# A change to a kernel

A Trainium2 kernel in raw Bass. Each change is traced through the code before it is run; then its result is given, and at the end why.

## The inputs

From the reference program:

~~~python
kernel_name = 'mk_conv_seq_d2_conv_nhwc512_r4_3c9ce2'
~~~

The reference program's inputs, by name, type and shape:

~~~text
x: float32 [4, 32, 32, 128]
L0_conv_attn_mask: float32 [16, 64, 64]
L0_conv_norm1_g: float32 [128]
L0_conv_norm1_b: float32 [128]
L0_conv_qkv_w: float32 [384, 128]
L0_conv_qkv_b: float32 [384]
L0_conv_proj_w: float32 [128, 128]
L0_conv_proj_b: float32 [128]
L0_conv_norm2_g: float32 [128]
L0_conv_norm2_b: float32 [128]
L0_conv_fc1_w: float32 [1024, 128]
L0_conv_fc1_b: float32 [1024]
L0_conv_fc2_w: float32 [128, 512]
L0_conv_fc2_b: float32 [128]
L1_conv_Wq: float32 [128, 16]
L1_conv_bq: float32 [16]
L1_conv_Wk: float32 [128, 16]
L1_conv_bk: float32 [16]
L1_conv_Wv: float32 [128, 128]
L1_conv_bv: float32 [128]
L1_conv_gamma: float32 [1]
~~~

## The kernel

This version passes the check below. Parts that the changes do not touch are left out, as marked.

~~~python
from contextlib import ExitStack
import concourse.bass as bass
import numpy as np
from concourse import mybir
F32 = mybir.dt.float32
F16 = mybir.dt.float16
BF16 = mybir.dt.bfloat16
ALU = mybir.AluOpType
ACT = mybir.ActivationFunctionType
AX = mybir.AxisListType
B, H, W, DIM = 4, 32, 32, 128
WIN, SHIFT = 8, 4
HEADS, HD = 16, 8
NWIN = (H // WIN) * (W // WIN)
WTOK = WIN * WIN
PAIRS = NWIN * B // 2
TOK = B * H * W
CHUNK = 512
CHUNKS = TOK // CHUNK
TPC = CHUNK // 128
HIDDEN = 4 * DIM
HBLK = HIDDEN // 128
CQK = DIM // 8
# ... lines 24 to 26 left out
WSCALE = 64.0
MSCALE = 256.0
VSCALE = 16.0
# ... lines 30 to 32 left out
BUFS = 4
def at(start, size):
    return bass.ds(start, size)
def build(nc, t):
    ctx = ExitStack()
    with ctx:
        def sb(name, shape, dt=F32):
            return ctx.enter_context(nc.sbuf_tensor(name, shape, dt))
        def sem(name):
            return ctx.enter_context(nc.semaphore(name))
# ... lines 43 to 52 left out
        ident = sb("ident", [128, 128])
        ident16 = sb("ident16", [128, 128], F16)
        identb = sb("identb", [128, 128], BF16)
        proj_w = sb("proj_w", [128, DIM])
        proj_ws = sb("proj_ws", [128, DIM])
        proj_w16 = sb("proj_w16", [128, 2, DIM], F16)
        proj_b = sb("proj_b", [128, DIM])
        fc1_w = sb("fc1_w", [128, 2 * HIDDEN])
        fc1_w16 = sb("fc1_w16", [128, 2, 2 * HIDDEN], F16)
        fc1_b = sb("fc1_b", [128, 2 * HBLK])
        fc1_bias = sb("fc1_bias", [128, 2 * HBLK])
        fc2_w = sb("fc2_w", [128, HBLK, DIM])
# ... lines 65 to 70 left out
        ln_const = sb("ln_const", [128, 3, TPC])
        mask_max = sb("mask_max", [128, 1])
        mask_any = sb("mask_any", [128, 1])
        x_all = sb("x_all", [128, PAIRS, DIM])
# ... lines 75 to 90 left out
        mask_f = until_mlp.enter_context(nc.sbuf_tensor("mask_f", [128, 2, NWIN, WTOK], F32))
        mask16 = until_mlp.enter_context(nc.sbuf_tensor("mask16", [128, 3, 2, NWIN, WTOK], BF16))
        xn_all = until_mlp.enter_context(nc.sbuf_tensor("xn_all", [128, PAIRS, 2, 128], F16))
        v_hi = until_mlp.enter_context(nc.sbuf_tensor("v_hi", [128, 2, HP, 2, 2, HD + 1], F16))
        v_lo = until_mlp.enter_context(nc.sbuf_tensor("v_lo", [128, 2, HP, 2, 2, HD + 1], F16))
        q_rows = until_mlp.enter_context(nc.sbuf_tensor("q_rows", [128, BUFS, HEADS, ROWS], F16))
        k_rows = until_mlp.enter_context(nc.sbuf_tensor("k_rows", [128, 2, HEADS, ROWS], F16))
# ... lines 98 to 103 stand in the diff
        rest_loaded = sem("rest_loaded")
        x_loaded = [sem(f"x_loaded{c}") for c in range(CHUNKS)]
# ... lines 106 to 113 left out
        qkv_b_ready = sem("qkv_b_ready")
        proj_w_scaled = sem("proj_w_scaled")
# ... lines 116 to 122 stand in the diff
        mask_summed = sem("mask_summed")
        mask_known = sem("mask_known")
# ... lines 125 to 130 left out
        ln_stats = sem("ln_stats")
        ln_pool = sem("ln_pool")
# ... lines 133 to 139 stand in the diff
        v_done = sem("v_done")
        rope_done = sem("rope_done")
# ... lines 142 to 161 left out
        norm_done = sem("norm_done")
        def wait(eng, s, value):
# ... lines 164 to 170 stand in the diff
        a_lo = sem("a_lo")
        a_turned = sem("a_turned")
# ... lines 173 to 195 left out
        def mlp_pool(pool):
            def rstd_of(c, u):
                pool.wait_ge(l2_stats, c * 2 + 2)
                wait(pool, l2_norm, c - 1)
                pool.tensor_tensor(veps2[:, u, :], mv2[:, u, :, 1], ln_const[:, 1, :], ALU.add).then_inc(l2_pool, 1)
                pool.tensor_tensor(nmean2[:, u, :], mv2[:, u, :, 0], ln_const[:, 2, :], ALU.mult).then_inc(l2_pool, 1)
                pool.wait_ge(l2_pool, c * 3 + 2)
                pool.tensor_tensor(rstd2[:, u, :], veps2[:, u, :], ln_const[:, 0, :], ALU.pow).then_inc(l2_pool, 1)
                pool.wait_ge(l2_pool, c * 3 + 3)
                pool.tensor_tensor(nmr2[:, u, :], nmean2[:, u, :], rstd2[:, u, :], ALU.mult).then_inc(l2_rstd, 1)
            def low_of_a(c, u):
# ... lines 207 to 209 left out
                pool.tensor_tensor(al[:, u].rearrange("p t d -> p (t d)"),
                                   a_all[:, at(c * TPC, TPC)].rearrange("p t e h d -> p (t e h d)"),
                                   ah[:, u].rearrange("p t d -> p (t d)"), ALU.subtract).then_inc(a_lo, 1)
            def residual(c, u):
                pool.wait_ge(rest_loaded, REST_LOADS)
                wait(pool, x1_ready, c - 1)
                pool.tensor_tensor(xb[:, u], x_all[:, at(c * TPC, TPC)],
                                   proj_b[:].unsqueeze(1).broadcast_to([128, TPC, DIM]), ALU.add).then_inc(xb_ready, 1)
            def body(c, u):
                if in_range(c, 0):
                    rstd_of(c, u)
                if in_range(c, -1):
                    low_of_a(c + 1, 1 - u)
                if in_range(c, -1):
                    residual(c + 1, 1 - u)
            def early(left):
# ... lines 226 to 229 left out
                if left == 1:
                    rstd_of(0, 0)
                    pool.wait_ge(fc1_w_hi, 1)
                    pool.tensor_tensor(fc1_w16[:, 1, :], w_scaled[:], fc1_w16[:, 0, :], ALU.subtract).then_inc(fc1_w_lo, 1)
# ... lines 234 to 246 left out
        def mlp_pe(pe):
# ... lines 248 to 291 left out
            def body(c, u):
                v = 1 - u
                if in_range(c, 0):
                    project(c, u)
                if in_range(c, 1):
                    for k in range(HBLK):
                        fc1(c - 1, v, k)
                        if 1 <= k < HBLK - 1:
                            fc2(c - 1, k - 1)
                if in_range(c, -1):
                    turn_a_waits(c + 1)
                if in_range(c, 1):
                    fc2(c - 1, HBLK - 2)
                if in_range(c, -1):
                    turn_a(v)
                if in_range(c, 0):
                    turn_y(c, u)
                if in_range(c, 1):
                    fc2(c - 1, HBLK - 1)
                    for k in range(TPC):
                        last = pe.matmul(ps[:, OUT_BANK, 128 * k:128 * k + 128], x1[:, v, k, :], ident[:],
                                         start=False, stop=True, skip_group_check=True)
                    last.then_inc(mlp_done, 1)
# ... lines 315 to 330 left out
        def mlp_dve(dve):
# ... lines 332 to 373 left out
            def body(c, u):
                if in_range(c, 0):
                    residual_sum(c, u)
                if in_range(c, 1):
                    hidden(c - 1, 0)
                if in_range(c, 0):
                    statistics(c, u)
                if in_range(c, 1):
                    hidden(c - 1, 1)
                if in_range(c, 0):
                    normalise(c, u)
                if in_range(c, 1):
                    hidden(c - 1, 2)
                    hidden(c - 1, 3)
                if in_range(c, -1):
                    turned_a(c + 1, 1 - u)
                if in_range(c, 0):
                    turned_y(c, u)
# ... lines 392 to 410 left out
        def mlp_act(act):
            def gate(b, k):
                act.wait_ge(gate_done, b * HBLK + k + 1)
                wait(act, h_done, b * HBLK + k - 1)
                act.activation(sg[:, k % 2, :], ps[:, GATE_BANK[k % 2], :], ACT.Silu,
                               bias=fc1_bias[:, HBLK + k:HBLK + k + 1], scale=1.0 / WSCALE).then_inc(silu_done, 1)
            def high_of_a(c, u):
                act.wait_ge(norm_done, min(c * TPC + TPC, PAIRS) if isinstance(c, int) else PAIRS)
# ... lines 419 to 423 left out
            def high_of_y(c, u):
                act.wait_ge(l2_turned, c + 1)
                act.activation(y_t[:, u, 0, :], ps[:, YT_BANK, :], ACT.Copy).then_inc(l2_hi, 1)
            def body(c, u):
                if in_range(c, 2):
                    act.wait_ge(mlp_done, c - 1)
                    act.activation(x2_all[:, :, at(c * 2 - 4, 2), :],
                                   ps[:, OUT_BANK, :].rearrange("p (w b q) -> p b w q", w=2, b=B),
                                   ACT.Identity, bias=cols[:, 0:1], scale=1.0).then_inc(x2_done, 1)
                if in_range(c, 1):
                    gate(c - 1, 0)
                    gate(c - 1, 1)
                if in_range(c, -1):
                    high_of_a(c + 1, 1 - u)
                if in_range(c, 1):
                    gate(c - 1, 2)
                    gate(c - 1, 3)
                if in_range(c, 0):
                    high_of_y(c, u)
            def early(left):
# ... lines 444 to 449 left out
                if left == 2:
                    act.wait_ge(fc1_w_scaled, 1)
                    act.activation(fc1_w16[:, 0, :], w_scaled[:], ACT.Copy).then_inc(fc1_w_hi, 1)
                if left == 1:
                    high_of_a(1, 1)
                    act.activation(fc2_ws[:].rearrange("p k d -> p (k d)"), fc2_w[:].rearrange("p k d -> p (k d)"),
                                   ACT.Copy, scale=1.0 / WSCALE).then_inc(fc2_w_ready, 1)
# ... lines 457 to 459 left out
        with ExitStack() as st:
            def tmp(name, shape, dt=F32):
                return st.enter_context(nc.sbuf_tensor(name, shape, dt))
            stats = tmp("stats", [128, CHUNKS, TPC, 6])
            mv = tmp("mv", [128, CHUNKS, TPC, 2])
            veps = tmp("veps", [128, CHUNKS, TPC])
            rstd = tmp("rstd", [128, CHUNKS, TPC])
# ... lines 467 to 475 stand in the diff
            rot = tmp("rot", [128, 2, 2, HEADS, HD])
            qk_t = tmp("qk_t", [128, 2, 2, 4, 128], F16)
            q_t2 = tmp("q_t2", [128, 2, 4, 128], F16)
            e_buf = tmp("e_buf", [128, 2, HEADS, WTOK])
# ... lines 480 to 482 left out
            S_BANK, ST_BANK, QKV_BANK, T1_BANK, T2_BANK, PV_BANK = 0, 2, 4, 5, 6, 7
            qkv_ps = ps[:, QKV_BANK, :]
            mx_ps = ps[:, S_BANK, 0:HEADS]
            v_ps = ps[:, T2_BANK, 256:256 + DIM]
            t1_ps = ps[:, T1_BANK, :].bitcast(F16).rearrange("p (a c q) -> p a c q", a=2, c=4)
            t2_ps = ps[:, T2_BANK, 0:256].bitcast(F16).rearrange("p (c q) -> p c q", c=4)
# ... lines 489 to 520 stand in the diff
            @block.sync
            def _(sp):
# ... lines 523 to 528 stand in the diff
                sp.wait_ge(keys_set, 1)
                def body(n, it, r):
                    if valid(n, -1):
                        sp.wait_ge(qt_ready, n + 2)
                        for j in range(4):
                            rows = slice(ROWS * j, ROWS * j + ROWS)
                            sp.dma_start(k_t[rows, (r + 1) % BUFS, j], qk_t[rows, (r + 1) % 2, 1]).then_inc(kz_ready[(r + 1) % 2], 16)
                steps(sp, body, nothing)
# ... lines 537 to 556 stand in the diff
                pe.wait_ge(v_set, 4)
                pe.wait_ge(rows_set, 4)
                def project(out, i, cols):
                    for n, (xs, ws) in enumerate(((0, 0), (0, 1), (1, 0))):
# ... lines 561 to 589 left out
                def turn(out, rows):
                    for c in range(4):
                        last = pe.transpose(out[:, c, :], rows[:, 4 * c:4 * c + 4, :].rearrange("p h r -> p (h r)"),
                                            ident16[:])
                    return last
                def body(n, it, r, parts):
                    u = r % 2
                    v = 1 - u
                    if valid(n, -2):
# ... lines 599 to 604 stand in the diff
                        turn(t1_ps[:, 0], q_rows[:, (r + 1) % BUFS])
                        turn(t1_ps[:, 1], k_rows[:, v]).then_inc(t1_done, 1)
                    if valid(n, 0):
# ... lines 608 to 617 stand in the diff
                        pe.wait_ge(ln_ready, CHUNKS)
                        for hp in range(HP):
                            out = pv_ps[:, hp].rearrange("p e r d -> p (e r d)")
                            for k, (p, w) in enumerate(((p_hi, v_hi), (p_hi, v_lo), (p_lo, v_hi))):
                                last = pe.matmul(out, p[:, v, 2 * hp:2 * hp + 2, :].rearrange("p h q -> p (h q)"),
                                                 w[:, v, hp].rearrange("p e r d -> p (e r d)"),
                                                 start=(k == 0 and hp == 0), stop=(k == 2), skip_group_check=True)
                        last.then_inc(pv_done, 1)
                    if valid(n, 1):
                        wait(pe, vlo_done, n - 1)
                        wait(pe, q2_ready, n)
                        project(v_ps, n - 1, slice(2 * DIM, 3 * DIM)).then_inc(v_done, 1)
                    if valid(n, 0):
# ... lines 631 to 651 stand in the diff
                    dve.memset(rows.bitcast(F32), 0.0).then_inc(rows_set, 1)
                dve.wait_ge(rows_set, 3)
                dve.memset(k_rows[:, :, :, MAXROW:MAXROW + 2], MSCALE).then_inc(rows_set, 1)
                def ln_stats_of(c):
                    dve.wait_ge(x_loaded[c], 16)
                    for k in range(TPC):
                        last = dve.bn_stats(stats[:, c, k, :], x_all[:, TPC * c + k, :])
                    last.then_inc(ln_stats, 1)
                    dve.wait_ge(ln_stats, 2 * c + 1)
                    for k in range(TPC):
                        last = dve.bn_aggr(mv[:, c, k, :], stats[:, c, k, :])
# ... lines 663 to 706 stand in the diff
                    v = 1 - u
                    if valid(n, -2):
                        dve.wait_ge(qk_done, n + 3)
                        wait(dve, r_done, n + 1)
                        x = qkv_ps[:, 0:2 * DIM].rearrange("p (a h d) -> p a h d", a=2, h=HEADS)
                        for dst, k in ((ta, 0), (tb, 1)):
# ... lines 713 to 721 stand in the diff
                            rows = slice(64 * e, 64 * e + 64)
                            last = dve.tensor_tensor(
                                v_lo[rows, u, :, e, :, 0:HD], v_ps[rows, :].rearrange("p (h r d) -> p h r d", r=2, d=HD),
                                v_hi[rows, u, :, e, :, 0:HD], ALU.subtract)
                        last.then_inc(vlo_done, 1)
                    if valid(n, 0):
                        dve.wait_ge(s_done, n + 1)
                        dve.tensor_reduce(mx_ps, ps[:, S_BANK:S_BANK + 2, :].rearrange("p b (h k) -> p (b h) k", h=8),
                                          AX.X, ALU.max).then_inc(max_done, 1)
# ... lines 731 to 733 left out
                        dve.tensor_scalar(hi, mx_ps, -1.0 / MSCALE, None, ALU.mult).then_inc(mhi_done, 1)
# ... lines 735 to 740 stand in the diff
                        dve.reciprocal(rec[:, v], pv_ps[:, :, :, 0, HD]).then_inc(rec_done, 1)
                        dve.wait_ge(rec_done, n - 2)
                        for r in range(2):
                            rows = slice(64 * r, 64 * r + 64)
                            last = dve.tensor_tensor(
                                a_all[rows, at(i, 1)].rearrange("p a e h d -> p h (a e) d"),
# ... lines 747 to 795 stand in the diff
                    if valid(n, -2):
                        act.wait_ge(r_done, n + 3)
                        copy(q_rows[:, (r + 2) % BUFS, :, 0:16].rearrange("p h (r d) -> p h r d", r=2),
                             rot[:, u, 0].unsqueeze(2).broadcast_to([128, HEADS, 2, HD]))
# ... lines 800 to 810 stand in the diff
                    if valid(n, 1):
                        act.wait_ge(v_done, n)
                        wait(act, pv_done, n - 2)
                        for e in range(2):
                            rows = slice(64 * e, 64 * e + 64)
                            last = copy(v_hi[rows, v, :, e, :, 0:HD],
                                        v_ps[rows, :].rearrange("p (h r d) -> p h r d", r=2, d=HD))
# ... lines 818 to 824 stand in the diff
                                                   (v_hi[0:64, :, :, 0, :, HD:HD + 1], WSCALE),
                                                   (v_hi[64:128, :, :, 1, :, HD:HD + 1], WSCALE))):
                    if k >= 1:
                        pool.wait_ge(v_set, k)
# ... lines 829 to 835 stand in the diff
                    pool.tensor_tensor(nmean[:, c, :], mv[:, c, :, 0], ln_const[:, 2, :], ALU.mult).then_inc(ln_pool, 1)
                    pool.wait_ge(ln_pool, 3 * c + 2)
# ... lines 838 to 882 stand in the diff
                    k = (r + 2) % BUFS
                    if valid(n, -2):
                        pool.wait_ge(rope_done, n + 3)
                        wait(pool, lo_done, n + 2)
                        pool.tensor_tensor(
                            rot[:, u].rearrange("p a h (s d) -> p (a h) s d", s=2),
                            ta[:, u].rearrange("p a h (s d) -> p (a h) s d", s=2),
                            tb[:, u].rearrange("p a h (s d) -> p (a h) s d", s=2)[:, :, ::-1, :], ALU.add)\
                            .then_inc(r_done, 1)
                    if valid(n, 2):
                        pool.wait_ge(phi_done, n - 1)
                        pool.tensor_tensor(p_lo[:, u], e_buf[:, u], p_hi[:, u], ALU.subtract).then_inc(plo_done, 1)
                    if valid(n, -2):
                        pool.wait_ge(hi_done, n + 3)
                        pool.tensor_tensor(q_rows[:, k, :, 16:24], rot[:, u, 0], q_rows[:, k, :, 0:8], ALU.subtract)
# ... lines 898 to 904 stand in the diff
        hid = sb("hid", [128, 2, CHUNK])
        mh = sb("mh", [128, 2, BT, 128], F16)
        mconst = sb("mconst", [128, 128], F16)
        val = sb("val", [128, 2, 2, BT, DIM + 4], F16)
        def mlp_steps(eng, body, pads=lambda: None):
# ... lines 910 to 964 left out
        with ExitStack() as st:
            def tmp(name, shape, dt=F32):
                return st.enter_context(nc.sbuf_tensor(name, shape, dt))
# ... lines 968 to 983 left out
            def two(bank):
# ... lines 985 to 997 left out
            def wait_low(eng, key):
                if by_vector(key):
                    eng.wait_ge(el_last, (key - TILES + BT) // 2 + 1)
                elif key >= 0:
                    eng.wait_ge(el_done, key + 1 - max(0, key - TILES + BT + 1) // 2)
            def other_half(eng, b, h, side):
                eng.wait_ge(fg_ready, fg_count(b, h))
                part = slice(512 * h, 512 * h + 512)
                rows, other = slice(64 * side, 64 * side + 64), slice(64 - 64 * side, 128 - 64 * side)
                eng.dma_start(yr[rows, b % 3, part], xr[other, b % 3, part]).then_inc(y_ready[b % 3], 16)
# ... lines 1008 to 1016 left out
            def _(pe):
# ... lines 1018 to 1029 left out
                def turn_x(b, h):
                    four_tiles(b, h, AUX, ident[:]).then_inc(xt_done, 1)
# ... lines 1032 to 1094 left out
                pe.wait_ge(x2_done, CHUNKS // 2)
                pe.wait_ge(at_ready, CHUNKS)
                project_fg(0, 0)
                pe.wait_ge(h_done, CHUNKS * HBLK)
                project_fg(1, 0)
                pe.wait_ge(x2_done, CHUNKS)
                pe.wait_ge(x1_ready, CHUNKS)
                project_fg(0, 1)
                project_fg(1, 1)
                pe.wait_ge(silu_done, CHUNKS * HBLK)
# ... lines 1105 to 1154 left out
            def _(dve):
# ... lines 1156 to 1159 left out
                def rows_of(b, h):
# ... lines 1161 to 1164 left out
                    dve.scalar_tensor_tensor(out=xr[:, b % 3, 512 * h:512 * h + 512], in0=ps[:, fg_bank(b, h), :],
                                             scalar=fg_b[:, 0:1], in1=fgh[:, count % 2, :], op0=ALU.add,
                                             op1=ALU.subtract).then_inc(fg_ready, 1)
                def low_values(b, h):
                    dve.wait_ge(v4_hi, 2 * b + h + 1)
                    dve.scalar_tensor_tensor(out=val[:, b % 2, 1, 4 * h:4 * h + 4, 0:DIM],
                                             in0=ps[:, v_bank(b, h), :].rearrange("p (n d) -> p n d", n=4),
                                             scalar=VSCALE, in1=val[:, b % 2, 0, 4 * h:4 * h + 4, 0:DIM],
                                             op0=ALU.mult, op1=ALU.subtract).then_inc(v4_ready, 1)
# ... lines 1174 to 1185 left out
                def maximum(k):
                    b, n = k // BT, k % BT
                    dve.wait_ge(s4_done, k + 1)
                    dve.tensor_reduce(mx[:, k:k + 1], two(s_bank(k)), AX.X, ALU.max, negate=True).then_inc(max4_done, 1)
# ... lines 1190 to 1200 left out
                def maxima_turned(b):
# ... lines 1202 to 1204 left out
                    dve.tensor_copy(mrows[:, b % 2, :], ps[:, AUX, :].bitcast(F16)).then_inc(mrow_ready, 1)
# ... lines 1206 to 1236 left out
                for T in range(TILES + LAG):
# ... lines 1238 to 1251 left out
                    if b < B:
                        if by_vector(T):
                            dve.wait_ge(eh_done, T + 1)
                            wait(dve, pv4_done, T - H_BUFS + 1)
                            dve.tensor_tensor(el[:, T % H_BUFS, :], e4[:, T % E_BUFS, :], eh[:, T % H_BUFS, :],
                                              ALU.subtract).then_inc(el_last, 1)
# ... lines 1258 to 1261 left out
            def _(act):
                act.wait_ge(pads_set, 10)
                def high_rows(b, h):
# ... lines 1265 to 1267 left out
                    act.activation(fgh[:, count % 2, :], ps[:, fg_bank(b, h), :], ACT.Identity, bias=fg_bm[:],
                                   scale=fg_b[:, 1:2]).then_inc(fg_hi, 1)
                def high_values(b, h):
                    act.wait_ge(v4_done, 2 * b + h + 1)
                    wait(act, pv4_done, (b - 1) * BT)
                    act.activation(val[:, b % 2, 0, 4 * h:4 * h + 4, 0:DIM],
                                   ps[:, v_bank(b, h), :].rearrange("p (n d) -> p n d", n=4), ACT.Copy,
                                   scale=VSCALE).then_inc(v4_hi, 1)
# ... lines 1276 to 1283 left out
                for T in range(TILES):
# ... lines 1285 to 1287 left out
                    act.activation(e4[:, T % E_BUFS, :], two(ST4), ACT.Exp).then_inc(exp4_done, 1)
# ... lines 1289 to 1294 left out
                    act.activation(eh[:, T % H_BUFS, :], e4[:, T % E_BUFS, :], ACT.Copy).then_inc(eh_done, 1)
            @block.gpsimd
            def _(pool):
                for T in range(TILES):
                    if not by_vector(T):
                        pool.wait_ge(eh_done, T + 1)
                        wait(pool, pv4_done, T - H_BUFS + 1)
                        pool.tensor_tensor(el[:, T % H_BUFS, :], e4[:, T % E_BUFS, :], eh[:, T % H_BUFS, :],
                                           ALU.subtract).then_inc(el_done, 1)
            @block.sync
            def _(sp):
                def store(b):
                    for j in range(3):
                        n = blocks(j)
                        sp.wait_ge(o_ready, 3 * b + j + 1)
# ... lines 1310 to 1341 left out
def kernel(**inputs):
# ... lines 1343 to 1356 left out
    mask = L0("attn_mask")
    both = np.stack([mask.transpose(1, 0, 2), mask.transpose(2, 0, 1)], 1)
    fc1_b = L0("fc1_b").reshape(2 * HBLK, 128).T
    low = np.repeat(np.array([0, 0, 1, 1, 0, 1, 0, 1], np.float32), CQK)
# ... lines 1361 to 1396 left out
~~~

## The check

Each version is built for the chip and then run in the instruction-level simulator with its race detector on. The run must end, and the outputs must be finite and agree with the reference within bounds. A version can fail by a data race, a semaphore race, a deadlock, NaN or inf, wrong values, a read of memory that it has not written, or a refusal by the build. The simulator fills memory that was never written with NaN and refuses most reads of bytes that still belong to an earlier tile. The race detector takes semaphore waits and drains, with what follows from them, as order. Queue order serves between TensorE's matmuls and transposes, except in the row-tile case below; on another engine it does not order a compute instruction's write after an earlier compute instruction's read, whatever the distance. It also counts as data races, when nothing orders them, two engines on one PSUM bank and 32-partition quadrant, reads included; two matmuls from different row tiles of one tiling mode into one bank and quadrant; and two Pool instructions in which different Q7 cores both read or both write the same 16 partitions, the cores being counted from each operand's start partition. A wait on an engine's compute instruction covers its earlier compute instructions. Most reads of SBUF or PSUM bytes last written under another tensor's name are refused, padding included.

## Change 1, to the kernel above

~~~diff
--- before.py
+++ after.py
@@ -98,6 +98,8 @@
         k_t = until_mlp.enter_context(nc.sbuf_tensor("k_t", [128, BUFS, 4, 4, 128], F16))
         ps = ctx.enter_context(nc.psum_tensor("ps", [128, 8, 512], F32))
         const_loaded = sem("const_loaded")
+        ln_loaded = sem("ln_loaded")
+        turn_loaded = sem("turn_loaded")
         qkv_loaded = sem("qkv_loaded")
         mask_loaded = sem("mask_loaded")
         attn_loaded = sem("attn_loaded")
@@ -116,7 +118,6 @@
         proj_w_hi = sem("proj_w_hi")
         proj_w_lo = sem("proj_w_lo")
         mask_hi = sem("mask_hi")
-        mask_rest = sem("mask_rest")
         mask_mid = sem("mask_mid")
         mask_lo = sem("mask_lo")
         mask_top = sem("mask_top")
@@ -133,7 +134,6 @@
         ln_rstd = sem("ln_rstd")
         ln_norm = sem("ln_norm")
         ln_hi = sem("ln_hi")
-        ln_lo = sem("ln_lo")
         ln_turned = sem("ln_turned")
         ln_ready = sem("ln_ready")
         qk_done = sem("qk_done")
@@ -164,7 +164,7 @@
             if not isinstance(value, int) or value > 0:
                 eng.wait_ge(s, value)
         block = ctx.enter_context(nc.Block())
-        REST = ((fc1_w, "fc1_w"), (fc1_b, "fc1_b"), (fc2_w, "fc2_w"), (ident, "ident"), (proj_b, "proj_b"),
+        REST = ((fc1_w, "fc1_w"), (fc1_b, "fc1_b"), (fc2_w, "fc2_w"), (proj_b, "proj_b"),
                 (cols, "cols"), (fg_w, "fg_w"), (fg_b, "fg_b"), (wv, "wv"), (bv, "bv"))
         REST_LOADS = 16 * len(REST)
         a_hi = sem("a_hi")
@@ -467,9 +467,7 @@
             nmean = tmp("nmean", [128, CHUNKS, TPC])
             nmr = tmp("nmr", [128, CHUNKS, TPC])
             warm = tmp("warm", [128, 1])
-            xn = tmp("xn", [128, 2, CHUNK])
-            xh = tmp("xh", [128, 2, CHUNK], F16)
-            xl = tmp("xl", [128, 2, CHUNK], F16)
+            xn = tmp("xn", [128, 4, CHUNK])
             mrest = tmp("mrest", [128, 2, NWIN, WTOK])
             ta = tmp("ta", [128, 2, 2, HEADS, HD])
             tb = tmp("tb", [128, 2, 2, HEADS, HD])
@@ -489,32 +487,27 @@
             pv_ps = ps[:, PV_BANK, 0:HP * 4 * (HD + 1)].rearrange("p (h e r d) -> p h e r d", h=HP, e=2, r=2)
             FIRST, LAST = -2, PAIRS + 2
             LOOP_FROM, LOOP_TO = 4, PAIRS - 4
-            EARLY = 3
-            def nothing(c):
+            LN_BANK = (PV_BANK, ST_BANK, ST_BANK + 1, PV_BANK, ST_BANK, PV_BANK, PV_BANK, PV_BANK)
+            LN_BANK_FREE = (0, 0, 0, 1, 2, 4, 6, 7)
+            def nothing(left):
                 pass
-            def peeled(body, norm, low, turn, numbers):
-                for n in numbers:
-                    c = n - FIRST + EARLY
-                    if c < CHUNKS:
-                        low(c)
+            def first_steps(body):
+                for n in range(FIRST, 0):
                     body(n, n // 2, n % BUFS)
-                    if c < CHUNKS:
-                        turn(c)
-                    if c + 1 < CHUNKS:
-                        norm(c + 1)
-            def first_steps(eng, body, norm=nothing, low=nothing, turn=nothing):
-                peeled(body, norm, low, turn, range(FIRST, 0))
-            def other_steps(eng, body, mlp_early, norm=nothing, low=nothing, turn=nothing):
-                peeled(body, norm, low, turn, range(0, LOOP_FROM))
+            def other_steps(eng, body, mlp_early):
+                for n in range(0, LOOP_FROM):
+                    body(n, n // 2, n % BUFS)
                 with eng.Fori(LOOP_FROM // BUFS, LOOP_TO // BUFS) as it:
                     for r in range(BUFS):
                         body(it * BUFS + r, it * 2 + r // 2, r)
                 for n in range(LOOP_TO, LAST + 1):
                     body(n, n // 2, n % BUFS)
                     mlp_early(LAST - n)
-            def steps(eng, body, mlp_early, **parts):
-                first_steps(eng, body, **parts)
-                other_steps(eng, body, mlp_early, **parts)
+            def steps(eng, body, mlp_early):
+                first_steps(body)
+                other_steps(eng, body, mlp_early)
+            def at_step(n, step):
+                return isinstance(n, int) and n == step
             def valid(n, lag):
                 return not isinstance(n, int) or 0 <= n - lag < PAIRS
             ATTN = ((sel33, "sel33"), (rope, "rope"), (identb, "identb"), (proj_w, "proj_w"))
@@ -523,6 +516,10 @@
                 for c in range(CHUNKS):
                     sp.dma_start(x_all[:, TPC * c:TPC * c + TPC, :],
                                  t["x"][:, TPC * c:TPC * c + TPC, :]).then_inc(x_loaded[c], 16)
+                    if c == 2:
+                        sp.wait_ge(qkv_loaded, 48)
+                        sp.wait_ge(turn_loaded, 16)
+                        sp.dma_start(mask_f[:], t["mask"]).then_inc(mask_loaded, 16)
                 for dst, name in REST:
                     sp.dma_start(dst[:], t[name]).then_inc(rest_loaded, 16)
                 sp.wait_ge(rows_set, 4)
@@ -537,20 +534,18 @@
             @block.tensor
             def _(pe):
                 def ln_turn(c):
-                    pe.wait_ge(ln_lo, c + 1)
-                    wait(pe, ln_ready, c)
-                    out = ps[:, PV_BANK, :].bitcast(F16).rearrange("p (t s q) -> p t s q", s=2, t=TPC)
-                    for s, src in enumerate((xh, xl)):
-                        for k in range(TPC):
-                            last = pe.transpose(out[:, k, s, :], src[:, c % 2, 128 * k:128 * k + 128], ident16[:])
+                    pe.wait_ge(ln_norm, c + 1)
+                    wait(pe, ln_ready, LN_BANK_FREE[c])
+                    for k in range(TPC):
+                        last = pe.transpose(ps[:, LN_BANK[c], 128 * k:128 * k + 128],
+                                            xn[:, c % 4, 128 * k:128 * k + 128], ident[:])
                     last.then_inc(ln_turned, 1)
-                pe.wait_ge(const_loaded, 32)
-                ln_turn(0)
                 pe.wait_ge(qkv_loaded, 48)
                 pe.matmul(ps[0:33, S_BANK, 0:3 * DIM], g1b1[:, 1:2].broadcast_to([128, 33]), qkv_w[:], start=True,
                           stop=True).then_inc(qkv_b_sum, 1)
-                ln_turn(1)
-                ln_turn(2)
+                pe.wait_ge(turn_loaded, 16)
+                ln_turn(0)
+                pe.wait_ge(const_loaded, 16)
                 pe.wait_ge(qkv_w_lo, 1)
                 pe.wait_ge(qkv_b_ready, 3)
                 pe.wait_ge(attn_loaded, 16 * len(ATTN))
@@ -599,6 +594,14 @@
                         wait(pe, rope_done, n + 2)
                         pe.wait_ge(ln_ready, (n + 2) // TPC + 1 if isinstance(n, int) and n < LOOP_FROM else CHUNKS)
                         project(qkv_ps[:, 0:2 * DIM], n + 2, slice(0, 2 * DIM)).then_inc(qk_done, 1)
+                    if at_step(n, -2):
+                        pe.wait_ge(mask_top, 1)
+                        pe.matmul(ps[0:1, T1_BANK, 0:1], mask_max[:], ln_const[:, 2, 0:1], start=True,
+                                  stop=True).then_inc(mask_summed, 1)
+                    if at_step(n, -1):
+                        ln_turn(2)
+                        pe.wait_ge(mask_known, 1)
+                        rest.append(pe.value_load(mask_any[0:1, 0:1].bitcast(mybir.dt.int32)))
                     if valid(n, -1):
                         wait(pe, lo_done, n + 2)
                         wait(pe, qt_ready, n + 1)
@@ -608,10 +611,19 @@
                         pe.wait_ge(kz_ready[u], it * 64 + 64)
                         wait(pe, mlo_done, n)
                         scores(qk_t[:, u, 0], k_t[:, r], it, parts).then_inc(s_done, 1)
+                    if at_step(n, 0):
+                        ln_turn(3)
+                        ln_turn(4)
+                    if at_step(n, 1):
+                        pe.wait_ge(ln_ready, 5)
+                    if at_step(n, 2):
+                        ln_turn(6)
                     if valid(n, 1):
                         wait(pe, q2_ready, n)
                         wait(pe, exp_done, n - 1)
                         scores_turned(k_t[:, (r - 1) % BUFS], q_t2[:, v], it if u else it - 1, parts).then_inc(st_done, 1)
+                    if at_step(n, 1):
+                        ln_turn(5)
                     if valid(n, 3):
                         wait(pe, plo_done, n - 2)
                         wait(pe, norm_done, n - 3)
@@ -631,21 +643,18 @@
                         wait(pe, mlo_done, n + 1)
                         wait(pe, q2_ready, n)
                         turn(t2_ps, q_rows[:, r]).then_inc(t2_done, 1)
-                def ln_turn_and_test(c):
-                    ln_turn(c)
-                    if c == EARLY:
-                        pe.wait_ge(mask_top, 1)
-                        pe.matmul(ps[0:1, S_BANK, 0:1], mask_max[:], ln_const[:, 2, 0:1], start=True,
-                                  stop=True).then_inc(mask_summed, 1)
-                first_steps(pe, lambda n, it, r: body(n, it, r, 1), turn=ln_turn_and_test)
+                    if at_step(n, -2):
+                        ln_turn(1)
+                    if at_step(n, 2):
+                        ln_turn(7)
+                rest = []
+                first_steps(lambda n, it, r: body(n, it, r, 1))
                 pe.wait_ge(mask_hi, 1)
-                pe.wait_ge(mask_known, 1)
-                rest = pe.value_load(mask_any[0:1, 0:1].bitcast(mybir.dt.int32))
-                with pe.If(rest > 0):
+                with pe.If(rest[0] > 0):
                     pe.wait_ge(mask_lo, 1)
-                    other_steps(pe, lambda n, it, r: body(n, it, r, 3), mlp_pe(pe)[1], turn=ln_turn)
-                with pe.If(rest < 1):
-                    other_steps(pe, lambda n, it, r: body(n, it, r, 1), mlp_pe(pe)[1], turn=ln_turn)
+                    other_steps(pe, lambda n, it, r: body(n, it, r, 3), mlp_pe(pe)[1])
+                with pe.If(rest[0] < 1):
+                    other_steps(pe, lambda n, it, r: body(n, it, r, 1), mlp_pe(pe)[1])
             @block.vector
             def _(dve):
                 for rows in (k_t[:, 0:2], q_rows[:], k_rows[:]):
@@ -663,44 +672,34 @@
                     last.then_inc(ln_stats, 1)
                 def ln_norm_of(c):
                     dve.wait_ge(ln_rstd, c + 1)
-                    if c >= 2:
-                        dve.wait_ge(ln_lo, c - 1)
-                        dve.wait_ge(ln_hi, c - 1)
+                    wait(dve, ln_turned, c - 3)
                     for k in range(TPC):
-                        last = dve.tensor_scalar(xn[:, c % 2, 128 * k:128 * k + 128], x_all[:, TPC * c + k, :],
+                        last = dve.tensor_scalar(xn[:, c % 4, 128 * k:128 * k + 128], x_all[:, TPC * c + k, :],
                                                  rstd[:, c, k:k + 1], nmr[:, c, k:k + 1], ALU.mult, ALU.add)
                     last.then_inc(ln_norm, 1)
+                def ln_lo_of(c):
+                    dve.wait_ge(ln_hi, c + 1)
+                    dve.tensor_tensor(xn_all[:, TPC * c:TPC * c + TPC, 1, :],
+                                      ps[:, LN_BANK[c], :].rearrange("p (t q) -> p t q", t=TPC),
+                                      xn_all[:, TPC * c:TPC * c + TPC, 0, :], ALU.subtract).then_inc(ln_ready, 1)
                 ln_stats_of(0)
                 ln_stats_of(1)
+                ln_stats_of(2)
+                ln_norm_of(0)
                 dve.wait_ge(qkv_loaded, 48)
                 dve.tensor_scalar(gains[:], g1b1[:], WSCALE, None, ALU.mult).then_inc(gains_ready, 1)
-                ln_norm_of(0)
-                ln_stats_of(2)
-                ln_norm_of(1)
-                ln_stats_of(3)
                 dve.wait_ge(qkv_b_sum, 1)
                 dve.tensor_tensor(b_sum[:], ps[0:33, S_BANK, 0:3 * DIM], qkv_b[:], ALU.add).then_inc(qkv_b_ready, 1)
-                ln_norm_of(2)
                 dve.wait_ge(qkv_b_ready, 1)
                 dve.tensor_scalar(qkv_b16[:], b_sum[:], WSCALE, None, ALU.mult).then_inc(qkv_b_ready, 1)
                 dve.wait_ge(qkv_b_ready, 2)
                 dve.scalar_tensor_tensor(out=qkv_b16[32:33, :], in0=b_sum[32:33, :], scalar=WSCALE,
                                          in1=qkv_b16[32:33, :], op0=ALU.mult, op1=ALU.subtract).then_inc(qkv_b_ready, 1)
-                dve.wait_ge(mask_hi, 1)
-                dve.tensor_tensor(mrest[:, 0], mask_f[:, 0], mask16[:, 0, 0], ALU.subtract).then_inc(mask_rest, 1)
-                ln_norm_of(3)
-                ln_stats_of(EARLY + 1)
-                def norm(c):
-                    if c == EARLY + 1:
-                        dve.wait_ge(mask_rest, 1)
-                        dve.tensor_reduce(mask_max[:], mrest[:, 0].rearrange("p w k -> p (w k)"), AX.X, ALU.max,
-                                          apply_absolute_value=True, negate=True).then_inc(mask_top, 1)
-                    if c == EARLY + 2:
-                        dve.wait_ge(mask_summed, 1)
-                        dve.tensor_copy(mask_any[0:1, :], ps[0:1, S_BANK, 0:1]).then_inc(mask_known, 1)
-                    ln_norm_of(c)
-                    if c + 1 < CHUNKS:
-                        ln_stats_of(c + 1)
+                ln_lo_of(0)
+                dve.wait_ge(mask_loaded, 16)
+                halves = mask_f[:, 0].rearrange("p w k -> p (w k)").bitcast(mybir.dt.uint16)
+                dve.tensor_reduce(mask_max[:], halves.rearrange("p (m two) -> p m two", two=2)[:, :, 0], AX.X,
+                                  ALU.max, negate=True).then_inc(mask_top, 1)
                 dve.wait_ge(attn_loaded, 16 * len(ATTN))
                 def body(n, it, r):
                     u = r % 2
@@ -713,9 +712,22 @@
                             last = dve.tensor_tensor(dst[:, u], x,
                                                      rope[:, k].unsqueeze(2).broadcast_to([128, 2, HEADS, HD]), ALU.mult)
                         last.then_inc(rope_done, 1)
+                    if at_step(n, -2):
+                        dve.wait_ge(mask_summed, 1)
+                        dve.tensor_copy(mask_any[0:1, :], ps[0:1, T1_BANK, 0:1]).then_inc(mask_known, 1)
+                    if at_step(n, -1):
+                        ln_lo_of(1)
+                        ln_stats_of(3)
+                    if at_step(n, 3):
+                        ln_lo_of(7)
                     if valid(n, -1):
                         dve.wait_ge(t1_done, n + 2)
                         dve.tensor_copy(qk_t[:, v], t1_ps).then_inc(qt_ready, 1)
+                    if at_step(n, -1):
+                        ln_lo_of(2)
+                        ln_stats_of(4)
+                        ln_stats_of(5)
+                        ln_stats_of(6)
                     if valid(n, 2):
                         dve.wait_ge(vhi_done, n - 1)
                         for e in range(2):
@@ -735,6 +747,14 @@
                         dve.wait_ge(mhi_done, n + 1)
                         dve.scalar_tensor_tensor(out=lo, in0=mx_ps, scalar=-1.0 / MSCALE, in1=hi,
                                                  op0=ALU.mult, op1=ALU.subtract).then_inc(mlo_done, 1)
+                    if at_step(n, 0):
+                        ln_lo_of(3)
+                        ln_lo_of(4)
+                        ln_stats_of(7)
+                    if at_step(n, 1):
+                        ln_lo_of(5)
+                    if at_step(n, 2):
+                        ln_lo_of(6)
                     if valid(n, 3):
                         i = n - 3
                         dve.wait_ge(pv_done, n - 2)
@@ -747,49 +767,41 @@
                                 pv_ps[rows, :, :, r, 0:HD],
                                 rec[rows, v].unsqueeze(3).broadcast_to([64, HP, 2, HD]), ALU.mult)
                         last.then_inc(norm_done, 1)
-                steps(dve, body, mlp_dve(dve)[1], norm=norm)
+                steps(dve, body, mlp_dve(dve)[1])
             @block.scalar
             def _(act):
-                for dst, name in ((ln_const, "ln_const"), (ident16, "ident16")):
-                    act.dma_start(dst[:], t[name]).then_inc(const_loaded, 16)
+                act.dma_start(ln_const[:], t["ln_const"]).then_inc(ln_loaded, 16)
                 for dst, name in ((g1b1, "g1b1"), (qkv_w, "qkv_w"), (qkv_b, "qkv_b")):
                     act.dma_start(dst[:], t[name]).then_inc(qkv_loaded, 16)
-                act.dma_start(mask_f[:], t["mask"]).then_inc(mask_loaded, 16)
+                act.dma_start(ident[:], t["ident"]).then_inc(turn_loaded, 16)
+                act.dma_start(ident16[:], t["ident16"]).then_inc(const_loaded, 16)
                 for dst, name in ATTN:
                     act.dma_start(dst[:], t[name]).then_inc(attn_loaded, 16)
                 def copy(out, in_):
                     return act.activation(out, in_, ACT.Copy)
                 def ln_hi_of(c):
-                    act.wait_ge(ln_norm, c + 1)
-                    if c >= 2:
-                        act.wait_ge(ln_turned, c - 1)
-                        act.wait_ge(ln_lo, c - 1)
-                    copy(xh[:, c % 2, :], xn[:, c % 2, :]).then_inc(ln_hi, 1)
-                def ln_turned_of(c):
                     act.wait_ge(ln_turned, c + 1)
-                    copy(xn_all[:, TPC * c:TPC * c + TPC].rearrange("p t s q -> p (t s q)"),
-                         ps[:, PV_BANK, :].bitcast(F16)).then_inc(ln_ready, 1)
+                    copy(xn_all[:, TPC * c:TPC * c + TPC, 0, :],
+                         ps[:, LN_BANK[c], :].rearrange("p (t q) -> p t q", t=TPC)).then_inc(ln_hi, 1)
+                def ln_norm_of(c):
+                    act.wait_ge(ln_rstd, c + 1)
+                    wait(act, ln_turned, c - 3)
+                    for k in range(TPC):
+                        last = act.activation(xn[:, c % 4, 128 * k:128 * k + 128], x_all[:, TPC * c + k, :],
+                                              ACT.Identity, bias=nmr[:, c, k:k + 1], scale=rstd[:, c, k:k + 1])
+                    last.then_inc(ln_norm, 1)
                 act.wait_ge(v_set, 4)
                 act.wait_ge(rows_set, 4)
                 act.activation(warm[:], v_hi[:, 0, 0, 0, 0, 0:1], ACT.Exp)
-                ln_hi_of(0)
                 act.wait_ge(gains_ready, 1)
                 act.activation(w_scaled[:, 0:3 * DIM], qkv_w[:], ACT.Identity, bias=0.0, scale=gains[:, 0:1])\
                     .then_inc(qkv_w_scaled, 1)
                 act.wait_ge(qkv_w_scaled, 1)
                 copy(qkv_w16[:, 0, :], w_scaled[:, 0:3 * DIM]).then_inc(qkv_w_hi, 1)
+                ln_hi_of(0)
+                ln_norm_of(1)
+                ln_norm_of(2)
                 ln_hi_of(1)
-                ln_turned_of(0)
-                act.wait_ge(mask_loaded, 16)
-                copy(mask16[:, 0], mask_f[:]).then_inc(mask_hi, 1)
-                ln_turned_of(1)
-                ln_hi_of(2)
-                ln_turned_of(2)
-                ln_hi_of(3)
-                act.wait_ge(attn_loaded, 16 * len(ATTN))
-                act.activation(proj_ws[:], proj_w[:], ACT.Copy, scale=WSCALE).then_inc(proj_w_scaled, 1)
-                act.wait_ge(proj_w_scaled, 1)
-                copy(proj_w16[:, 0, :], proj_ws[:]).then_inc(proj_w_hi, 1)
                 def body(n, it, r):
                     u = r % 2
                     v = 1 - u
@@ -800,11 +812,28 @@
                         wait(act, t1_done, n + 1)
                         copy(k_rows[:, u].rearrange("p h (r d) -> p h r d", d=HD)[:, :, 0:3:2, :],
                              rot[:, u, 1].unsqueeze(2).broadcast_to([128, HEADS, 2, HD])).then_inc(hi_done, 1)
+                    if at_step(n, -1):
+                        act.wait_ge(mask_loaded, 16)
+                        copy(mask16[:, 0], mask_f[:]).then_inc(mask_hi, 1)
+                        ln_norm_of(3)
+                        ln_norm_of(4)
+                        act.wait_ge(attn_loaded, 16 * len(ATTN))
+                        act.activation(proj_ws[:], proj_w[:], ACT.Copy, scale=WSCALE).then_inc(proj_w_scaled, 1)
+                        act.wait_ge(proj_w_scaled, 1)
+                        copy(proj_w16[:, 0, :], proj_ws[:]).then_inc(proj_w_hi, 1)
+                    if at_step(n, 0):
+                        ln_hi_of(3)
+                        ln_hi_of(4)
+                    if at_step(n, 2):
+                        ln_hi_of(6)
                     if valid(n, 1):
                         act.wait_ge(st_done, n)
                         wait(act, plo_done, n - 2)
                         act.activation(e_buf[:, v], ps[:, ST_BANK:ST_BANK + 2, :].rearrange("p b (h q) -> p (b h) q", h=8),
                                        ACT.Exp).then_inc(exp_done, 1)
+                    if at_step(n, 1):
+                        ln_hi_of(5)
+                        ln_norm_of(6)
                     if valid(n, 0):
                         act.wait_ge(t2_done, n + 1)
                         copy(q_t2[:, u], t2_ps).then_inc(q2_ready, 1)
@@ -818,7 +847,15 @@
                         last.then_inc(vhi_done, 1)
                         act.wait_ge(exp_done, n)
                         copy(p_hi[:, v], e_buf[:, v]).then_inc(phi_done, 1)
-                steps(act, body, mlp_act(act)[1], norm=ln_hi_of, turn=ln_turned_of)
+                    if at_step(n, -2):
+                        ln_hi_of(2)
+                    if at_step(n, 0):
+                        ln_norm_of(5)
+                    if at_step(n, 1):
+                        ln_norm_of(7)
+                    if at_step(n, 2):
+                        ln_hi_of(7)
+                steps(act, body, mlp_act(act)[1])
             @block.gpsimd
             def _(pool):
                 for k, (part, value) in enumerate(((v_hi[:], 0.0), (v_lo[:], 0.0),
@@ -829,7 +866,7 @@
                     pool.memset(part, value).then_inc(v_set, 1)
                 pool.wait_ge(v_set, 4)
                 pool.memset(k_t[:, 2:BUFS].bitcast(F32), 0.0).then_inc(keys_set, 1)
-                pool.wait_ge(const_loaded, 32)
+                pool.wait_ge(ln_loaded, 16)
                 def ln_rstd_of(c):
                     pool.wait_ge(ln_stats, 2 * c + 2)
                     pool.tensor_tensor(veps[:, c, :], mv[:, c, :, 1], ln_const[:, 1, :], ALU.add).then_inc(ln_pool, 1)
@@ -838,45 +875,12 @@
                     pool.tensor_tensor(rstd[:, c, :], veps[:, c, :], ln_const[:, 0, :], ALU.pow).then_inc(ln_pool, 1)
                     pool.wait_ge(ln_pool, 3 * c + 3)
                     pool.tensor_tensor(nmr[:, c, :], nmean[:, c, :], rstd[:, c, :], ALU.mult).then_inc(ln_rstd, 1)
-                def ln_lo_of(c):
-                    pool.wait_ge(ln_hi, c + 1)
-                    if c >= 2:
-                        pool.wait_ge(ln_turned, c - 1)
-                    pool.tensor_tensor(xl[:, c % 2, :], xn[:, c % 2, :], xh[:, c % 2, :], ALU.subtract)\
-                        .then_inc(ln_lo, 1)
                 ln_rstd_of(0)
                 ln_rstd_of(1)
-                ln_lo_of(0)
-                ln_rstd_of(2)
-                ln_lo_of(1)
                 pool.wait_ge(qkv_w_hi, 1)
                 pool.tensor_tensor(qkv_w16[:, 1, :], w_scaled[:, 0:3 * DIM], qkv_w16[:, 0, :], ALU.subtract)\
                     .then_inc(qkv_w_lo, 1)
-                ln_rstd_of(3)
-                ln_lo_of(2)
-                ln_rstd_of(EARLY + 1)
-                def norm(c):
-                    if c + 1 < CHUNKS:
-                        ln_rstd_of(c + 1)
-                    if c + 1 == CHUNKS:
-                        pool.wait_ge(proj_w_hi, 1)
-                        pool.tensor_tensor(proj_w16[:, 1, :], proj_ws[:], proj_w16[:, 0, :], ALU.subtract)\
-                            .then_inc(proj_w_lo, 1)
-                    if c == EARLY + 2:
-                        pool.wait_ge(mask_known, 1)
-                        with pool.If(pool.value_load(mask_any[0:1, 0:1].bitcast(mybir.dt.int32)) > 0):
-                            pool.tensor_tensor(mrest[:, 1].rearrange("p w k -> p (w k)"),
-                                               mask_f[:, 1].rearrange("p w k -> p (w k)"),
-                                               mask16[:, 0, 1].rearrange("p w k -> p (w k)"), ALU.subtract)\
-                                .then_inc(mask_mid, 1)
-                            pool.wait_ge(mask_mid, 1)
-                            pool.tensor_copy(mask16[:, 1].rearrange("p s w k -> p (s w k)"),
-                                             mrest[:].rearrange("p s w k -> p (s w k)")).then_inc(mask_mid, 1)
-                            pool.wait_ge(mask_mid, 2)
-                            pool.tensor_tensor(mask16[:, 2].rearrange("p s w k -> p (s w k)"),
-                                               mrest[:].rearrange("p s w k -> p (s w k)"),
-                                               mask16[:, 1].rearrange("p s w k -> p (s w k)"), ALU.subtract)\
-                                .then_inc(mask_lo, 1)
+                ln_rstd_of(2)
                 pool.wait_ge(rows_set, 4)
                 def body(n, it, r):
                     u = r % 2
@@ -898,7 +902,33 @@
                         pool.memset(q_rows[:, k, :, MAXROW:MAXROW + 2], 0.0)
                         pool.tensor_tensor(k_rows[:, u, :, 8:16], rot[:, u, 1], k_rows[:, u, :, 0:8], ALU.subtract)\
                             .then_inc(lo_done, 1)
-                steps(pool, body, mlp_pool(pool)[1], norm=norm, low=ln_lo_of)
+                    if at_step(n, -1):
+                        ln_rstd_of(3)
+                        ln_rstd_of(4)
+                        pool.wait_ge(mask_known, 1)
+                        with pool.If(pool.value_load(mask_any[0:1, 0:1].bitcast(mybir.dt.int32)) > 0):
+                            pool.wait_ge(mask_hi, 1)
+                            pool.tensor_tensor(mrest[:].rearrange("p s w k -> p (s w k)"),
+                                               mask_f[:].rearrange("p s w k -> p (s w k)"),
+                                               mask16[:, 0].rearrange("p s w k -> p (s w k)"), ALU.subtract)\
+                                .then_inc(mask_mid, 1)
+                            pool.wait_ge(mask_mid, 1)
+                            pool.tensor_copy(mask16[:, 1].rearrange("p s w k -> p (s w k)"),
+                                             mrest[:].rearrange("p s w k -> p (s w k)")).then_inc(mask_mid, 1)
+                            pool.wait_ge(mask_mid, 2)
+                            pool.tensor_tensor(mask16[:, 2].rearrange("p s w k -> p (s w k)"),
+                                               mrest[:].rearrange("p s w k -> p (s w k)"),
+                                               mask16[:, 1].rearrange("p s w k -> p (s w k)"), ALU.subtract)\
+                                .then_inc(mask_lo, 1)
+                    if at_step(n, 0):
+                        ln_rstd_of(5)
+                        ln_rstd_of(6)
+                    if at_step(n, 2):
+                        ln_rstd_of(7)
+                        pool.wait_ge(proj_w_hi, 1)
+                        pool.tensor_tensor(proj_w16[:, 1, :], proj_ws[:], proj_w16[:, 0, :], ALU.subtract)\
+                            .then_inc(proj_w_lo, 1)
+                steps(pool, body, mlp_pool(pool)[1])
         until_mlp.close()
         x2_all = sb("x2_all", [128, B, NWIN, WTOK])
         sg = sb("sg", [128, 2, CHUNK])
~~~

### Trace

1. Hunks in order.
 - Semaphores: adds `ln_loaded`, `turn_loaded`; drops `mask_rest`, `ln_lo`. `ident` leaves `REST`.
 - `xn` goes from 2 to 4 slots of 512 fp32; `xh`, `xl` go.
 - `LN_BANK` (7, 2, 3, 7, 2, 7, 7, 7) and `LN_BANK_FREE` (0, 0, 0, 1, 2, 4, 6, 7) appear; `peeled` becomes plain steps with `at_step` hooks.
 - SP: the mask load moves behind x chunk 2.
 - PE: fp32 transposes of `xn`, spread over steps -2 to 2; the mask sum moves to `T1_BANK`; `rest` becomes a list.
 - DVE: only `ln_norm_of(0)`, the new `ln_lo_of` from PSUM, and a uint16 mask test.
 - ACT: `ln_hi_of` from PSUM, `ln_norm_of(1..7)`.
 - Pool: `ln_lo_of` goes, the mask remainder moves to step -1, `ln_rstd_of(3..7)` go into steps -1, 0 and 2.

2. Constants: CHUNKS = 4096/512 = 8, PAIRS = 32, TPC = 4, steps run from -2; steps -2 to 3 are unrolled with integer n, so every hook fires once. Space: `xn` grows 4 KiB per partition, while `xh` and `xl` free 2 KiB each, so the sum is level.

3. New loads. Pool waits `ln_loaded` 16 before reading `ln_const`. PE waits `turn_loaded` 16 before `ln_turn(0)` reads `ident`, and `const_loaded` 16 before `ident16`. PE's read of `ln_const` in the mask sum follows from `ln_norm` 1, behind `ln_rstd` 1, behind Pool's wait. SP waits `qkv_loaded` 48 and `turn_loaded` 16 before the mask load; both are issued by ACT with no wait in front. Those close.

4. Can two engines meet one `ln_norm` wait? DVE makes increment 1, ACT the rest. ACT runs `ln_hi_of(0)` before `ln_norm_of(1)`, and that waits `ln_turned` 1, which PE gives only after `ln_norm` 1. The increments are chained. `ln_hi`, `ln_turned` and `ln_ready` each come from one engine in chunk order.

5. `xn` slots: chunk 4 reuses slot 0 with `wait(act, ln_turned, 1)`, chunk 5 slot 1 with 2, chunk 6 slot 2 with 3, chunk 7 slot 3 with 4. Each waits for the transpose that read the slot.

6. Banks. Bank 7 carries chunks 0, 3, 5, 6, 7, gated on `ln_ready` 1, 4, 6, 7; each is the previous user's subtraction. Bank 2 carries chunks 1 and 4, gated on 2. DVE reads a bank only after `ln_hi`, so ACT and DVE do not meet there. `scores_turned` first writes banks 2 and 3 at step 1, after `pe.wait_ge(ln_ready, 5)`. The first PV product at step 3 waits `ln_ready` 8. The PSUM collision rule, by bank and quadrant, is kept at these places.

7. Mask test. The low 16 bits of each fp32 are reduced by maximum, negated and summed against `ln_const[:, 2, 0:1]`, the factor that turns mean into `nmean`. The bank is 5; DVE copies it before `mask_known`, and PE waits `mask_known` before the first `t1_ps` transpose. The write and the read are ordered. If low bits exist, Pool builds `mrest` after `mask_hi`, and PE waits `mask_lo`.

8. Progress through the prelude. ACT's `ln_hi_of(1)` needs `ln_turned` 2, given at the end of PE's step -2. PE there needs `ln_ready` 1 (DVE, after ACT's `ln_hi_of(0)`), `mask_top` (DVE) and `ln_norm` 2 (ACT, just before). No cycle.

9. Step -1. PE's `ln_turn(2)` needs `ln_norm` 3, from ACT's prelude. PE's transpose needs `lo_done` 1, from Pool's step -2 behind `hi_done` 1, which ACT gives before its `ln_hi_of(2)`. DVE does `ln_lo_of(1)`, `ln_lo_of(2)` and statistics 3 to 6. Pool does `ln_rstd_of(3)` and `(4)`, reaching `ln_rstd` 5. ACT's `ln_norm_of(3)` and `(4)` need 4 and 5. Progress holds.

10. Step 0. ACT's `ln_hi_of(3)` and `(4)` need `ln_turned` 4 and 5, which PE gives after the scores. Pool's `ln_rstd_of(5)` and `(6)` need `ln_stats` 12 and 14, from DVE's step -1; `ln_rstd` reaches 7. ACT ends with `ln_norm_of(5)`, needing 6. DVE does statistics 7. Progress holds.

11. Step 1. PE passes `ln_ready` 5, issues `scores_turned`, then `ln_turn(5)` on `ln_norm` 6. ACT does the exponential, `ln_hi_of(5)` and `ln_norm_of(6)` (`ln_rstd` 7, present), then the value copies and `phi_done` 1. Its last hook is `if at_step(n, 1): ln_norm_of(7)`, which opens with `act.wait_ge(ln_rstd, c + 1)`, that is 8.

12. Who gives `ln_rstd` 8? Pool has three in the prelude, two at step -1 and two at step 0: seven. The eighth is `ln_rstd_of(7)` under `if at_step(n, 2)`, at the end of Pool's step 2. Could Pool reach it while ACT is parked at the end of step 1?

13. Pool step 2 first waits `rope_done` 5. PE's project(4) needs `rope_done` 4 and `ln_ready` 2, so DVE can give it. `phi_done` 1 is present, so `p_lo` proceeds. Then `pool.wait_ge(hi_done, n + 3)` asks for 5, because `valid(2, -2)` is 0 <= 4 < 32.

14. `hi_done` gains one per ACT step, on the `k_rows` copy at the head of the body: step -2 gives 1, -1 gives 2, 0 gives 3, 1 gives 4, 2 gives 5. The fifth lies in ACT's step 2, behind the parked `ln_norm_of(7)` in ACT's own program. The `q_rows` copy beside it carries no increment.

15. So ACT at the end of step 1 waits for Pool's `ln_rstd` 8, and Pool at step 2 waits for ACT's `hi_done` 5. The Trainium skill's hang page names unsatisfiable semaphore waits as a cause of hangs. Neither wait depends on timing or on the mask, since both branches of PE's `If` lead here. The peers then stop too: PE's `ln_turn(7)` needs `ln_norm` 8, and DVE waits behind it.

16. Remaining places. The removed `ln_lo` and `mask_rest` have no printed waiter left. `proj_w_lo` sits after `ln_rstd_of(7)` in Pool's step 2 and is never reached. Operands look legal: fp32 transposes into fp32 PSUM, one PSUM input per DVE instruction, no PSUM operand on Pool.

17. Weighing: the accesses traced up to step 1 are ordered, and no operand stands out for refusal. The cycle between `ln_norm_of(7)` at ACT step 1 and `ln_rstd_of(7)` at Pool step 2 is certain on every schedule. The forecast is a deadlock.

Verdict before the run: it deadlocks (chance of passing: 3 in 100).

### Result

The version deadlocked.

~~~text
DeadlockException: Deadlock detected!
simulate(): machine quiescent with 14 timeline(s) still parked — deadlock:
  Core 0: ACT waits for PL, PL waits for ACT.
  The program has branches, so an instruction said to be still to come may never run.
  Core 0: ACT is stuck at I-3898 (EventSemaphore, just before kernel.py:790): ln_rstd (Sem141) is 7 and must be >= 8. PL I-4211 (TensorTensor, kernel.py:877) would add 1, but comes 6 instructions after I-4202, where PL is stuck.
  Core 0: PL is stuck at I-4202 (TensorTensor, kernel.py:901): hi_done (Sem152) is 4 and must be >= 5. ACT I-39
~~~

## Trying a fix

Steps 12 to 15 found it: `ln_rstd` 7 of 8 is ACT's wait in `ln_norm_of(7)`, and `hi_done` 4 of 5 is Pool's. The message is cut at `ACT I-39`. Pool must run `ln_rstd_of(7)` before that second wait; the end of its step 1 keeps ACT's placement.

~~~diff
--- before.py
+++ after.py
@@ -924,6 +924,7 @@
                         ln_rstd_of(5)
                         ln_rstd_of(6)
+                    if at_step(n, 1):
+                        ln_rstd_of(7)
                     if at_step(n, 2):
-                        ln_rstd_of(7)
                         pool.wait_ge(proj_w_hi, 1)
                         pool.tensor_tensor(proj_w16[:, 1, :], proj_ws[:], proj_w16[:, 0, :], ALU.subtract)\
~~~

Pool's step 1 needs only `hi_done` 4, from the head of ACT's step 1, and `ln_stats` 16, from DVE's step 0, so `ln_rstd` 8 comes without ACT's step 2. Pool's order of chunks and the counts of `ln_pool` stay. Steps 2 and 3 then close: `ln_turned` 8, `ln_hi` 8, `ln_ready` 8. The risk is a fault in the later, unrun part, likely in left-out lines; the printed waits show none. Chance of passing: 85 in 100.

The patched version passed the check.

The pass confirms that giving `ln_rstd` 8 one Pool step earlier cures the deadlock; the patched version was not run on a chip. It adds no wait and gives up no part of the change. The forecast's "needs only" is false: Pool's step 1 also waits `rope_done` 4, which DVE gives at the head of its step 1, and `lo_done` 3, Pool's own. Its "must" is too strong: placing `ln_norm_of(7)` in ACT's step 2, behind the copy that gives `hi_done` 5, would break this cycle too, which was not run.

## Why change 1 failed

The rule comes from the code: each engine follows its own program, and neither parked engine can pass its wait to reach the increment that the other needs. Before the change Pool's `norm` ran `ln_rstd_of(c + 1)` one chunk ahead, so chunk 7's followed step 0 and `ln_norm_of(7)` followed step 1. A chip would hang too, which was not run.

The trace in hindsight. The forecast was right, and steps 11 to 15 decided it. One remark in step 15 is false: "DVE waits behind it", meaning PE's `ln_turn(7)`. In step 2 DVE's `ln_lo_of(6)` waits for `ln_hi` 7, which ACT gives in its own step 2 through `ln_hi_of(6)`, so DVE waits on ACT directly. Step 1 is inexact as well: PE runs `ln_turn(0)` before step -2. The first result confirms progress as far as ACT's end of step 1 and Pool's step 2. The pass of the patched version shows the check content with the banks of step 6, and with the mask hand-off of step 7 on the branch that the run took; which branch that was is not printed.

To carry over. When work is moved within the programs of several engines, check for each wait whether the producer can reach its increment without needing, directly or through other engines, an increment that comes after that wait in the waiter's program.
